# Chunk pass: start-up loads of later x chunks, router, output weights and gate bias are reordered, part of them into the first pair's interleaved plan

A Trainium2 kernel in Tile, reviewed for correctness before it was run.

## The reference

~~~python
import numpy as np
import jax
import jax.numpy as jnp
def _softmax(x, axis=-1):
    return jax.nn.softmax(x, axis=axis)
def _gelu(x):
    return jax.nn.gelu(x, approximate=True)
def _silu(x):
    return jax.nn.silu(x)
def _sigmoid(x):
    return jax.nn.sigmoid(x)
def _layernorm(x, axis=-1, eps=1e-05):
    m = jnp.mean(x, axis=axis, keepdims=True)
    v = jnp.var(x, axis=axis, keepdims=True)
    return (x - m) / jnp.sqrt(v + eps)
def _scatter_add(tgt, idx, src, axis=0):
    return tgt.at[idx].add(src)
def _segment_sum(src, seg, n):
    return jax.ops.segment_sum(src, seg, n)
kernel_name = 'mk_adaln_d1_jaxref_r4_e2a5cf'
def setup_inputs(seed: int=0):
    np.random.seed(seed)
    _w = jnp.asarray
    def _L0_attn_setup():
        import jax, jax.numpy as jnp
        import numpy as np
        D = 256
        H = 16
        DH = 64
        K = 4
        C = H * DH
        def _causal_conv(x, w, b):
            y = jax.lax.conv_general_dilated(x, w, window_strides=(1,), padding=[(K - 1, 0)], feature_group_count=C, dimension_numbers=('NCH', 'OIH', 'NCH'))
            return y + b[None, :, None]
        key = jax.random.key(seed)
        ks = jax.random.split(key, 16)
        s = 0.02
        w = lambda k, shape: jax.random.normal(k, shape, jnp.float32) * s
        return {'hidden_states': jax.random.normal(ks[0], (4, 512, D), jnp.float32), 'Wq': w(ks[1], (C, D)), 'Wk': w(ks[2], (C, D)), 'Wv': w(ks[3], (C, D)), 'Wa': w(ks[4], (H, D)), 'ba': jnp.zeros((H,), jnp.float32), 'Wb': w(ks[5], (H, D)), 'bb': jnp.zeros((H,), jnp.float32), 'conv_q_w': w(ks[6], (C, 1, K)), 'conv_q_b': jnp.zeros((C,), jnp.float32), 'conv_k_w': w(ks[7], (C, 1, K)), 'conv_k_b': jnp.zeros((C,), jnp.float32), 'conv_v_w': w(ks[8], (C, 1, K)), 'conv_v_b': jnp.zeros((C,), jnp.float32), 'Wg': w(ks[9], (C, D)), 'bg': jnp.zeros((C,), jnp.float32), 'Wo': w(ks[10], (D, C))}
    _L0_attn_in = _L0_attn_setup()
    def _L0_ffn_setup():
        import jax, jax.numpy as jnp
        import numpy as np
        S, B, H, F, E, K = (512, 2, 256, 512, 8, 2)
        def _moe_forward(hidden_states, router_w, w1, b1, w2, b2):
            s, b, h = hidden_states.shape
            T = s * b
            x = hidden_states.reshape(T, h)
            logits = jnp.einsum('th,eh->te', x, router_w)
            topk_logits, topk_idx = jax.lax.top_k(logits, K)
            probs = jax.nn.softmax(topk_logits, axis=-1)
            combine = jnp.zeros((T, E), dtype=x.dtype)
            combine = combine.at[jnp.arange(T)[:, None], topk_idx].add(probs.astype(x.dtype))
            hmid = jnp.einsum('th,efh->etf', x, w1) + b1[:, None, :]
            hmid = jax.nn.gelu(hmid, approximate=False)
            y = jnp.einsum('etf,ehf->eth', hmid, w2) + b2[:, None, :]
            out = jnp.einsum('eth,te->th', y, combine)
            return out.reshape(s, b, h)
        key = jax.random.key(seed)
        ks = jax.random.split(key, 6)
        std = 0.02
        return {'hidden_states': jax.random.normal(ks[0], (S, B, H), dtype=jnp.float32), 'router_w': jax.random.normal(ks[1], (E, H), dtype=jnp.float32) * std, 'w1': jax.random.normal(ks[2], (E, F, H), dtype=jnp.float32) * (1.0 / np.sqrt(H)), 'b1': jnp.zeros((E, F), dtype=jnp.float32), 'w2': jax.random.normal(ks[3], (E, H, F), dtype=jnp.float32) * (1.0 / np.sqrt(F)), 'b2': jnp.zeros((E, H), dtype=jnp.float32)}
    _L0_ffn_in = _L0_ffn_setup()
    _L0_c = _w((lambda *s: np.random.randn(*s).astype(np.float32) * 0.05)(4, 256))
    _L0_wmod = _w((lambda *s: np.random.randn(*s).astype(np.float32) * 0.05)(256, 6 * 256) * 256 ** (-0.5))
    _d = {'L0_attn_hidden_states': _L0_attn_in['hidden_states'], 'L0_attn_Wq': _L0_attn_in['Wq'], 'L0_attn_Wk': _L0_attn_in['Wk'], 'L0_attn_Wv': _L0_attn_in['Wv'], 'L0_attn_Wa': _L0_attn_in['Wa'], 'L0_attn_ba': _L0_attn_in['ba'], 'L0_attn_Wb': _L0_attn_in['Wb'], 'L0_attn_bb': _L0_attn_in['bb'], 'L0_attn_conv_q_w': _L0_attn_in['conv_q_w'], 'L0_attn_conv_q_b': _L0_attn_in['conv_q_b'], 'L0_attn_conv_k_w': _L0_attn_in['conv_k_w'], 'L0_attn_conv_k_b': _L0_attn_in['conv_k_b'], 'L0_attn_conv_v_w': _L0_attn_in['conv_v_w'], 'L0_attn_conv_v_b': _L0_attn_in['conv_v_b'], 'L0_attn_Wg': _L0_attn_in['Wg'], 'L0_attn_bg': _L0_attn_in['bg'], 'L0_attn_Wo': _L0_attn_in['Wo'], 'L0_ffn_router_w': _L0_ffn_in['router_w'], 'L0_ffn_w1': _L0_ffn_in['w1'], 'L0_ffn_b1': _L0_ffn_in['b1'], 'L0_ffn_w2': _L0_ffn_in['w2'], 'L0_ffn_b2': _L0_ffn_in['b2'], 'L0_c': _L0_c, 'L0_wmod': _L0_wmod}
    _x0 = _d['L0_attn_hidden_states']
    _d['L0_attn_hidden_states'] = jax.random.normal(jax.random.fold_in(jax.random.key(seed), 1), (4, 1024, 256), dtype=_x0.dtype)
    del _x0
    return _d
def reference(L0_attn_hidden_states, L0_attn_Wq, L0_attn_Wk, L0_attn_Wv, L0_attn_Wa, L0_attn_ba, L0_attn_Wb, L0_attn_bb, L0_attn_conv_q_w, L0_attn_conv_q_b, L0_attn_conv_k_w, L0_attn_conv_k_b, L0_attn_conv_v_w, L0_attn_conv_v_b, L0_attn_Wg, L0_attn_bg, L0_attn_Wo, L0_ffn_router_w, L0_ffn_w1, L0_ffn_b1, L0_ffn_w2, L0_ffn_b2, L0_c, L0_wmod):
    def _L0_attn_ref(hidden_states, Wq, Wk, Wv, Wa, ba, Wb, bb, conv_q_w, conv_q_b, conv_k_w, conv_k_b, conv_v_w, conv_v_b, Wg, bg, Wo):
        import jax, jax.numpy as jnp
        import numpy as np
        D = 256
        H = 16
        DH = 64
        K = 4
        C = H * DH
        def _causal_conv(x, w, b):
            y = jax.lax.conv_general_dilated(x, w, window_strides=(1,), padding=[(K - 1, 0)], feature_group_count=C, dimension_numbers=('NCH', 'OIH', 'NCH'))
            return y + b[None, :, None]
        B, T, _ = hidden_states.shape
        q = jnp.einsum('btd,cd->bct', hidden_states, Wq)
        k = jnp.einsum('btd,cd->bct', hidden_states, Wk)
        v = jnp.einsum('btd,cd->bct', hidden_states, Wv)
        q = jax.nn.silu(_causal_conv(q, conv_q_w, conv_q_b))
        k = jax.nn.silu(_causal_conv(k, conv_k_w, conv_k_b))
        v = jax.nn.silu(_causal_conv(v, conv_v_w, conv_v_b))
        q = q.transpose(0, 2, 1).reshape(B, T, H, DH)
        k = k.transpose(0, 2, 1).reshape(B, T, H, DH)
        v = v.transpose(0, 2, 1).reshape(B, T, H, DH)
        k = k / jnp.maximum(jnp.linalg.norm(k, axis=-1, keepdims=True), 1e-12)
        alpha = jax.nn.sigmoid(jnp.einsum('btd,hd->bth', hidden_states, Wa) + ba)
        beta = jax.nn.sigmoid(jnp.einsum('btd,hd->bth', hidden_states, Wb) + bb)
        def step(S, xs):
            kt, vt, qt, at, bt = xs
            v_old = jnp.einsum('bhij,bhj->bhi', S, kt)
            upd = vt - at[..., None] * v_old
            dS = upd[..., :, None] * kt[..., None, :]
            S = jnp.clip(at[..., None, None] * S + bt[..., None, None] * dS, -5.0, 5.0)
            ot = jnp.einsum('bhij,bhj->bhi', S, qt)
            return (S, ot)
        S0 = jnp.zeros((B, H, DH, DH), hidden_states.dtype)
        xs = (k.transpose(1, 0, 2, 3), v.transpose(1, 0, 2, 3), q.transpose(1, 0, 2, 3), alpha.transpose(1, 0, 2), beta.transpose(1, 0, 2))
        _, ys = jax.lax.scan(step, S0, xs)
        y = ys.transpose(1, 0, 2, 3).reshape(B, T, C)
        g = jax.nn.silu(jnp.einsum('btd,cd->btc', hidden_states, Wg) + bg)
        y = y * g
        out = jnp.einsum('btc,dc->btd', y, Wo)
        return out
    def _L0_ffn_ref(hidden_states, router_w, w1, b1, w2, b2):
        import jax, jax.numpy as jnp
        import numpy as np
        S, B, H, F, E, K = (512, 2, 256, 512, 8, 2)
        def _moe_forward(hidden_states, router_w, w1, b1, w2, b2):
            s, b, h = hidden_states.shape
            T = s * b
            x = hidden_states.reshape(T, h)
            logits = jnp.einsum('th,eh->te', x, router_w)
            topk_logits, topk_idx = jax.lax.top_k(logits, K)
            probs = jax.nn.softmax(topk_logits, axis=-1)
            combine = jnp.zeros((T, E), dtype=x.dtype)
            combine = combine.at[jnp.arange(T)[:, None], topk_idx].add(probs.astype(x.dtype))
            hmid = jnp.einsum('th,efh->etf', x, w1) + b1[:, None, :]
            hmid = jax.nn.gelu(hmid, approximate=False)
            y = jnp.einsum('etf,ehf->eth', hmid, w2) + b2[:, None, :]
            out = jnp.einsum('eth,te->th', y, combine)
            return out.reshape(s, b, h)
        return _moe_forward(hidden_states, router_w, w1, b1, w2, b2)
    x = L0_attn_hidden_states
    mod = (_silu(L0_c) @ L0_wmod).reshape(L0_c.shape[0], 6, 1, -1)
    sa, ca, ga, sb, cb, gb = (mod[:, 0], mod[:, 1], mod[:, 2], mod[:, 3], mod[:, 4], mod[:, 5])
    ga = (2 * (ga >= 0) - 1) * jnp.maximum(jnp.abs(ga), 0.25)
    gb = (2 * (gb >= 0) - 1) * jnp.maximum(jnp.abs(gb), 0.25)
    h = _layernorm(x, axis=-1) * (1 + ca) + sa
    x = x + ga * _L0_attn_ref(h, L0_attn_Wq, L0_attn_Wk, L0_attn_Wv, L0_attn_Wa, L0_attn_ba, L0_attn_Wb, L0_attn_bb, L0_attn_conv_q_w, L0_attn_conv_q_b, L0_attn_conv_k_w, L0_attn_conv_k_b, L0_attn_conv_v_w, L0_attn_conv_v_b, L0_attn_Wg, L0_attn_bg, L0_attn_Wo)
    h = _layernorm(x, axis=-1) * (1 + cb) + sb
    x = x + gb * _L0_ffn_ref(h, L0_ffn_router_w, L0_ffn_w1, L0_ffn_b1, L0_ffn_w2, L0_ffn_b2)
    return x
_drawn_inputs = setup_inputs
def setup_inputs(seed=0):
    import zlib
    import numpy as np
    out = dict(_drawn_inputs(seed))
    spreads = {'L0_attn_ba': (0.0, 0.8),
     'L0_attn_bb': (0.0, 0.8),
     'L0_attn_conv_q_b': (0.0, 0.8),
     'L0_attn_conv_k_b': (0.0, 0.8),
     'L0_attn_conv_v_b': (0.0, 0.8),
     'L0_attn_bg': (0.0, 0.8),
     'L0_ffn_b1': (0.0, 0.66),
     'L0_ffn_b2': (0.0, 0.452)}
    factors = {'L0_attn_Wq': 8.0,
     'L0_attn_Wk': 8.0,
     'L0_attn_Wv': 8.0,
     'L0_attn_Wa': 8.0,
     'L0_attn_Wb': 8.0,
     'L0_attn_conv_q_w': 8.0,
     'L0_attn_conv_k_w': 8.0,
     'L0_attn_conv_v_w': 8.0,
     'L0_attn_Wg': 8.0,
     'L0_attn_Wo': 8.0}
    for name, (base, spread) in spreads.items():
        noise = np.random.default_rng([zlib.crc32(name.encode()), seed]).standard_normal(out[name].shape)
        drawn = base * np.exp(spread * noise) if base else spread * noise
        out[name] = jnp.asarray(drawn.astype(out[name].dtype))
    for name, factor in factors.items():
        out[name] = (out[name] * factor).astype(out[name].dtype)
    return out
~~~

## The kernel before

This version passed the check below.

Parts that the change does not touch are left out, as marked.

~~~python
from contextlib import ExitStack
import concourse.bass as bass
import concourse.tile as tile
from concourse import mybir
from concourse._compat import with_exitstack
F32 = mybir.dt.float32
I32 = mybir.dt.int32
U32 = mybir.dt.uint32
AF = mybir.ActivationFunctionType
ALU = mybir.AluOpType
AX = mybir.AxisListType
PSUM = bass.MemoryType.PSUM
B, D, C, NH, DH, KC = 4, 256, 1024, 16, 64, 4
HP = NH // 2
TC, TH, TE = 32, 16, 8
TP = 2 * TC
BL = 256
NE, NF = 8, 512
P = 128
RW = D + 8
TOK, DIF, FIRST, WHO = D, D + 1, D + 2, D + 4
CLIP = 5.0
SAFE = 4.99
SILU_MIN = -0.28
DOUBTS = 32
LN_EPS = 1e-5
NORM_EPS = 1e-12
GATE_MIN = 0.25
PLAN = "dccckklkblckzldkclkkckkkllknlldvvccvckckccckkkbkkkdccnvkkbccbkvcckdckkkkvccvvcczvbcnckkkccckrvrkrhtttcxrrhtttcvrrcctcchvrzhccvvzcnctsxttchtcvztsbcctrtchctrcrtctvcnnvrzsccscctvtscvscvsvccscttvvtsvc"
_C = {}
# ... lines 31 to 36 left out
C_COLS = _at
C_SHORT = P + NE
def apart(tc, later, earlier):
    tc.declare_no_dep(later.ins, earlier.ins, reason="rows of different tokens or places")
def behind(tc, later, *earlier):
    for one in earlier:
        tc.add_manual_dep(
            later.ins,
            one.ins.name,
            mybir.DependencyInfo(mybir.DependencyClass.Sync, mybir.DependencyReason.DATA),
            reason="rows written there",
        )
def by_batch(outside, rows):
    for h in range(2):
        for b in range(B):
            n, m = (h * B + b) * TH, (b * 2 + h) * TH
            yield outside[n : n + TH], rows[m : m + TH]
def modulation(tc, a, modt, run, modc=None):
    nc = tc.nc
    first = 6 - modt.shape[1]
    CA, GA, CB, GB = 1 - first, 2 - first, 4 - first, 5 - first
    n = P // (B * run)
    with tc.tile_pool(name="m_sb", bufs=1) as mp, tc.tile_pool(
        name="m_ps", bufs=2, space=PSUM
    ) as mps:
        wmod = mp.tile([P, 2, 6 * D], F32, name="wmod")
        nc.scalar.dma_start(wmod, a["wmod"])
        cT = mp.tile([P, 2, B], F32, name="cT")
        nc.sync.dma_start(cT, a["cT"])
        scT = mp.tile([P, 2, B], F32, name="scT")
        nc.scalar.activation(scT, cT, AF.Silu)
        scB = mp.tile([P, 2, n, B, run], F32, name="scB")
# ... lines 69 to 74 left out
        if modc is not None:
            ps = mps.tile([P, 2, 2, B], F32, name="ps_modc")
# ... lines 77 to 88 left out
        for g in range(first // 2, 3):
            ps = mps.tile([P, 512], F32, name="ps_mod")
# ... lines 91 to 101 left out
        for m in (GA, GB):
            sgn = mp.tile([P, D], F32, name=f"sgn{m}")
            nc.vector.tensor_scalar(sgn, modt[:, m], 0.0, 2.0, ALU.is_ge, ALU.mult)
            mag = mp.tile([P, D], F32, name=f"mag{m}")
# ... lines 106 to 111 left out
def layernorm(nc, modt, eps):
    def norm_mod(pool, x, shift, scale, name, eng=None):
        eng = eng or nc.vector
        st = pool.tile([P, 6], F32, name=f"{name}_st")
        nc.vector.bn_stats(st, x)
        mv = pool.tile([P, 2], F32, name=f"{name}_mv")
        nc.vector.bn_aggr(mv, st)
        rs = pool.tile([P, 1], F32, name=f"{name}_rs")
        nc.scalar.activation(rs, mv[:, 1:2], AF.Sqrt, bias=eps)
        nc.vector.reciprocal(rs, rs)
        h = pool.tile([P, D], F32, name=f"{name}_h")
        nc.vector.tensor_scalar(h, x, mv[:, 0:1], rs, ALU.subtract, ALU.mult)
        eng.tensor_tensor(h, h, modt[:, scale], ALU.mult)
        eng.tensor_tensor(h, h, modt[:, shift], ALU.add)
        return h
    return norm_mod
@with_exitstack
def adaln_block(ctx: ExitStack, tc: tile.TileContext, a: dict, out: bass.AP):
    nc = tc.nc
    nch = a["x"].shape[0]
    x1_dram = nc.dram_tensor("x1_scratch", [nch, P, D], F32, kind="Internal").ap()
    cst = ctx.enter_context(tc.tile_pool(name="cst", bufs=1))
    consts = cst.tile([P, C_SHORT], F32, name="consts")
    nc.sync.dma_start(consts, a["consts"][:, :C_SHORT])
    con = {k: consts[:, lo:hi] for k, (lo, hi) in _C.items() if hi <= C_SHORT}
    ones = cst.tile([P, P], F32, name="ones")
    nc.vector.memset(ones, 1.0)
    eps = cst.tile([P, 1], F32, name="eps")
    nc.vector.memset(eps, LN_EPS)
    modt = cst.tile([P, 4, D], F32, name="modt")
    modc = cst.tile([P, 2, 2, B], F32, name="modc")
    norm_mod = layernorm(nc, modt, eps)
    n_safe = cst.tile([1, 3], I32, name="n_safe")
# ... lines 145 to 147 left out
    with tc.tile_pool(name="n_ps", bufs=1, space=PSUM) as pp:
        ps = pp.tile([1, 1], F32, name="ps_ok")
# ... lines 150 to 164 left out
class Routes:
    def __init__(self, nc, pool, nch, con, ones, modt):
        self.room = nch * P + BL
        dram = lambda name, shape: nc.dram_tensor(name, shape, F32, kind="Internal").ap()
# ... lines 169 to 172 left out
        self.spare = pool.tile([1, 1], F32, name="spare_main")
        self.next = pool.tile([P, NE], F32, name="next")
        nc.vector.tensor_scalar(self.next, con["iota8"], float(self.room), None, ALU.mult)
        self.before = pool.tile([P, P], F32, name="before")
        nc.vector.tensor_tensor_scan(self.before, ones, con["ident"], 0.0, ALU.mult, ALU.add)
        nc.vector.tensor_tensor(self.before, self.before, con["ident"], ALU.subtract)
        self.zero = pool.tile([P, RW], F32, name="zero_row")
        nc.gpsimd.memset(self.zero, 0.0)
        nc.gpsimd.memset(self.zero[:, TOK : TOK + 1], float(nch * P))
        toks = pool.tile([P, 4], F32, name="toks")
# ... lines 183 to 188 left out
        self.h = [pool.tile([P, RW], F32, name=f"row_h{i}") for i in range(2)]
# ... lines 190 to 193 left out
        self.of = pool.tile([P, self.nb], F32, name="of_all")
        self.pad = pool.tile([P, 2, self.nb], F32, name="pad_all")
        self.ok = pool.tile([P, 2], F32, name="ok")
        self.nc, self.pool, self.nch, self.iota8 = nc, pool, nch, con["iota8"]
        self.sent = []
        self.peak = pool.tile([P, 2, 1 + nch * TC], F32, name="peak")
# ... lines 200 to 202 left out
        self.free = pool.tile([P, 2, NE], F32, name="free")
        nc.gpsimd.memset(self.free, -1.0)
    def plan(self, room):
        nc, pool, nch, iota8 = self.nc, self.pool, self.nch, self.iota8
        NB = self.nb
        NJ = nch * P // BL
        OVER = 1.0 / BL
# ... lines 210 to 269 left out
        table = pool.tile([1, NB, 2], I32, name="table")
# ... lines 271 to 291 left out
def chunks(ctx, tc, a, nch, con, ones, modt, modc, x1_dram, rt, out):
    nc = tc.nc
    GA, SB, CB, GB = range(4)
    ident, iota8 = con["ident"], con["iota8"]
    npair = nch // 2
    wp = ctx.enter_context(tc.tile_pool(name="c_w", bufs=1))
    bp = ctx.enter_context(tc.tile_pool(name="c_buf", bufs=1))
    s1 = ctx.enter_context(tc.tile_pool(name="c_one", bufs=1))
    s2 = ctx.enter_context(tc.tile_pool(name="c_two", bufs=2))
    s3 = ctx.enter_context(tc.tile_pool(name="c_thr", bufs=3))
    ps_c = ctx.enter_context(tc.tile_pool(name="c_psc", bufs=3, space=PSUM))
    ps_s = ctx.enter_context(tc.tile_pool(name="c_pss", bufs=1, space=PSUM))
    ps_g = ctx.enter_context(tc.tile_pool(name="c_psg", bufs=3, space=PSUM))
    E = mybir.EngineType
    ctx.enter_context(tc.manual_schedule(engines={E.PE, E.DVE, E.Activation, E.Pool}))
    is_open, done = {}, set()
    def take(pool, shape, name, tag=None, bufs=1, **more):
# ... lines 309 to 313 left out
        return pool.tile(shape, F32, name=name, tag=tag, **more)
    def close(*tags):
        for tag in tags:
            is_open[tag] -= 1
            assert is_open[tag] >= 0, tag
    def need(*what):
        assert done.issuperset(what), what
    banks = [0]
    def bank(shape, name):
        banks[0] += 1
        return ps_g.tile(shape, F32, name=name, tag="g")
    half_p = lambda p: slice(p * 64, p * 64 + 64)
    quads = [slice(b * 32, b * 32 + 32) for b in range(B)]
    def weight(name, shape, eng):
        t = wp.tile(list(shape), F32, name=f"w_{name}")
        eng.dma_start(t, a[name])
        return t
    QC, KK, VC = 0, 1, 2
    x_of = {}
    def load_x(c, eng=nc.sync):
        x_of[c] = take(s3, [P, D], "x", bufs=9)
        for there, here in by_batch(a["x"][c], x_of[c]):
            eng.dma_start(here, there)
    def load_kq(hp):
        w = s3.tile([P, 2, 2, P], F32, name="w_kq")
        for x, i in ((KK, 0), (QC, 1)):
            nc.sync.dma_start(w[:, :, i], a["w_qkv"][:, :, x, hp])
        return w
    def load_v(hp):
        w = s3.tile([P, 2, P], F32, name="w_v", bufs=3)
        nc.sync.dma_start(w, a["w_qkv"][:, :, VC, hp])
        wg = s3.tile([P, 2, P], F32, name="w_gt", bufs=4)
        for p in range(2):
            nc.sync.dma_start(wg[:, :, half_p(p)], a["w_g"][:, :, p, hp * DH : (hp + 1) * DH])
        return w, wg
    w_next, v_next = [], []
    wmod = take(s2, [P, 2, 6 * D], "wmod", tag="kq", bufs=2)
    nc.scalar.dma_start(wmod[:, :, : 2 * D], a["wmod"][:, :, : 2 * D])
    few = take(s1, [P, 2 * P + 4 * B], "cond", tag="o", padded_shape=[P, 2 * HP * DH])
    cT, scT = [few[:, x * 2 * B : (x + 1) * 2 * B].rearrange("p (c b) -> p c b", c=2) for x in range(2)]
    scB = few[:, 4 * B :].rearrange("p (c b t) -> p c b t", c=2, b=B)
    nc.sync.dma_start(cT, a["cT"])
    for c, eng in enumerate((nc.sync, nc.scalar)):
        load_x(c, eng)
    conv = weight("conv", (P, 3, HP, KC + 1), nc.scalar)
    nc.scalar.dma_start(wmod[:, :, 2 * D :], a["wmod"][:, :, 2 * D :])
    w_next += [load_kq(0), load_kq(1)]
    w_ab = weight("w_ab", (P, 2, 2 * NH), nc.sync).rearrange("x c (s h p) -> x c s p h", s=2, p=2)
    b_ab = wp.tile([P, 2 * NH], F32, name="w_b_ab")
    nc.sync.dma_start(b_ab, a["b_ab"][0].partition_broadcast(P))
    b_ab = b_ab.rearrange("o (s h p) -> o s p h", s=2, p=2)
    v_next += [load_v(0), load_v(1)]
    rw = weight("router", (P, 2, NE), nc.sync)
    S = bp.tile([P, B, HP, DH], F32, name="S")
    nc.gpsimd.memset(S, 0.0)
    eye = bp.tile([P, TH * (TC + 1) + 1], F32, name="eye")
    nc.gpsimd.memset(eye, 0.0)
    nc.gpsimd.memset(eye[:, 0 :: TC + 1], 1.0)
    diag = lambda z: z.rearrange("p t s -> p (t s)")[:, 0 : TC * TC : TC + 1]
    zero = bp.tile([P, TC], F32, name="zero")
    nc.gpsimd.memset(zero, 0.0)
    root = bp.tile([P, TC], F32, name="root")
    nc.gpsimd.memset(root, -0.5)
    T_all = bp.tile([P, 4, TE * (TC + 1)], F32, name="T")
    nc.gpsimd.memset(T_all, 0.0)
    T = T_all.rearrange("p x y -> p (x y)")[:, : TC * TC].rearrange("p (s t) -> p s t", t=TC)
    T_blocks = T_all[:, :, : TE * TC].rearrange("p x (s t) -> p x s t", t=TC)
    T_diag = T_all.rearrange("p x y -> p (x y)")[:, : TC * TC : TC + 1]
    hT = [bp.tile([P, 2, 2, B, KC - 1 + TC], F32, name=f"hT{i}") for i in range(2)]
    nc.gpsimd.memset(hT[0][:, :, 0, :, : KC - 1], 0.0)
    def statistics(rows):
        n = len(rows)
        mv = take(s1, [P, n, 2], "mv", padded_shape=[P, 8, 2])
        for i, x in enumerate(rows):
            st = s1.tile([P, 6], F32, name="st")
# ... lines 389 to 411 left out
    def routing(chunks, hs):
        for (c, _), line in zip(chunks, hs):
# ... lines 414 to 421 left out
            for dc in range(2):
                nc.tensor.matmul(ps, lhsT=hT2[:, dc], rhs=rw[:, dc], start=(dc == 0), stop=(dc == 1))
            close("wA")
            lg = take(s1, [P, NE], "lg")
            nc.scalar.copy(lg, ps)
            yield
            top = s1.tile([P, NE], F32, name="top")
            idx = s1.tile([P, NE], U32, name="idx")
# ... lines 430 to 447 left out
            few = s1.tile([P, 4 + NE], F32, name="few")
# ... lines 449 to 469 left out
            at = s2.tile([P, 2], U32, name="at")
# ... lines 471 to 519 left out
    class Pair:
# ... lines 521 to 552 left out
        def decays(self):
# ... lines 554 to 586 left out
            twice = s1.tile([P, 2, 32], F32, name="a_twice")
# ... lines 588 to 628 left out
        def values(self):
# ... lines 630 to 632 left out
            for hp in range(HP):
# ... lines 634 to 654 left out
                nc.scalar.activation(
                    gate[:, hp].rearrange("p x b t -> p (x b t)"),
                    ps.rearrange("p y t -> p (y t)"),
                    AF.Silu,
                    bias=b_gt[:, hp : hp + 1],
                )
                yield
# ... lines 662 to 666 left out
        def rows_of_k(self):
# ... lines 668 to 670 left out
            for par in range(2):
                kend.append(take(s3, [P, HP, 2, DH], "kend", bufs=3))
                for x in range(2):
                    need(("kq", self.g))
# ... lines 675 to 697 left out
            k_t = s1.tile([P, 2, TC], F32, name="k_t")
# ... lines 699 to 703 left out
        def triangle(self):
# ... lines 705 to 708 left out
            for par in range(2):
                two = [bank([P, HP, 2, TC], "ps_kk") for _ in range(2)]
                at = banks[0]
                for hp in range(HP):
                    for p in range(2):
                        for b, q in enumerate(quads):
                            nc.tensor.matmul(
                                two[p][q, hp],
                                lhsT=kq[half_p(p), 0, hp, par, b],
                                rhs=kq[half_p(p), :, hp, par, b],
                                start=True,
                                stop=True,
# ... lines 721 to 738 left out
            A = A_all[:, :, : TH * TH].rearrange("p x (t s) -> p x t s", t=TH)
# ... lines 740 to 751 left out
            spread = s2.tile([P, 2, TC], F32, name="spread")
# ... lines 753 to 759 left out
            w_t = s1.tile([P, TC], F32, name="w_t")
            nc.vector.tensor_tensor(w_t, be, rk, ALU.mult)
            close("ab")
            wr = s1.tile([P, TC], F32, name="wr")
# ... lines 764 to 786 left out
            for x in range(2):
# ... lines 788 to 795 left out
                X = take(s1, [P, TE, TE], "X")
# ... lines 797 to 820 left out
            r_r = s1.tile([P, 32], F32, name="r_r")
# ... lines 822 to 831 left out
        def scaled(self):
# ... lines 833 to 841 left out
            for w in (1, 0):
                for par in range(2):
                    sc = take(s1, [P, HP, B, TC], "sc", tag=("kk", "kk_r")[par])
                    for p in range(2):
                        nc.sync.dma_start(
                            sc[half_p(p)].rearrange("q h b t -> q (h b t)"),
                            at_heads(g, w, p, par).partition_broadcast(DH),
                        )
# ... lines 850 to 853 left out
                    if w == 1:
                        last = take(s3, [P, B, HP], "last", bufs=3)
                        nc.gpsimd.tensor_copy(last.rearrange("q b h -> q h b"), sc[:, :, :, TC - 1])
                        self.last.append(last)
# ... lines 858 to 933 left out
    class Chunk:
        def __init__(self, pair, par):
            self.pair, self.par, self.c = pair, par, 2 * pair.g + par
        def passes(self, prev):
# ... lines 938 to 942 left out
            ps_z = [ps_c.tile([P, HP, DH], F32, name="ps_z", tag="c") for _ in range(2)]
            for hp in range(HP):
                for p in range(2):
                    nc.tensor.matmul(
                        ps_z[p][:, hp],
                        lhsT=v[hp // 2][half_p(p), hp % 2, par].rearrange("q b t -> q (b t)"),
                        rhs=ident[half_p(p), half_p(p)],
                        start=(hp == 0),
                        stop=False,
# ... lines 952 to 960 left out
            for hp in range(HP):
                for p in range(2):
                    for b, q in enumerate(quads):
                        nc.tensor.matmul(
                            ps_z[p][q, hp],
                            lhsT=kq[half_p(p), 0, hp, par, b],
                            rhs=S[half_p(p), b, hp],
                            start=False,
                            stop=True,
# ... lines 970 to 980 left out
            for p in range(2):
                ps = ps_c.tile([P, HP, DH], F32, name="ps_u", tag="c")
# ... lines 983 to 997 left out
            ps_o = [ps_c.tile([P, HP, DH], F32, name="ps_o", tag="c") for _ in range(2)]
            for hp in range(HP):
                for p in range(2):
                    for b, q in enumerate(quads):
                        nc.tensor.matmul(
                            ps_o[p][q, hp],
                            lhsT=kq[half_p(p), 1, hp, par, b],
                            rhs=S[half_p(p), b, hp],
                            start=(hp == 0),
                            stop=False,
# ... lines 1008 to 1014 left out
            def state(b2):
                ps = ps_s.tile([P, 2, HP, DH], F32, name="ps_s")
                for hp in range(HP):
                    for i in range(2):
                        for p in range(2):
                            q = quads[2 * b2 + i]
                            nc.tensor.matmul(
                                ps[half_p(p), i, hp],
                                lhsT=kend[q, hp, p],
                                rhs=u[q, hp, p],
# ... lines 1025 to 1088 left out
        def finish(self):
            c, x1 = self.c, self.pair.x[self.par]
            ps_w = bank([P, D], "ps_w")
            for hp in range(HP):
                nc.tensor.matmul(
                    ps_w,
                    lhsT=self.yT[:, hp].rearrange("q b t -> q (b t)"),
                    rhs=w_o[:, hp],
                    start=(hp == 0),
                    stop=(hp == HP - 1),
# ... lines 1099 to 1152 left out
    g_dram = nc.dram_tensor("g_scratch", [npair, 2, 32, B, TC], F32, kind="Internal").ap()
# ... lines 1154 to 1166 left out
    finished = []
    def work(streams, plan):
        for name in plan:
            if name in streams:
                next(streams[name], None)
        for left in streams.values():
            for _ in left:
                pass
    def preparing(pair):
        return dict(
            n=pair.rows(),
            r=pair.routes(),
# ... lines 1179 to 1202 left out
    def loads(first):
        for c in range(first, min(first + 2, nch)):
            load_x(c)
            yield
    def both_of(pair, prev):
# ... lines 1208 to 1216 left out
    def channels_modulation():
# ... lines 1218 to 1230 left out
        nc.vector.tensor_scalar_add(modc[:, :, 1], modc[:, :, 1], 1.0)
    def rows_modulation():
        nc.vector.tensor_copy(scB, scT.unsqueeze(3).to_broadcast([P, 2, B, TC]))
        yield
# ... lines 1235 to 1251 left out
            gate, sgn, mag = modt[:, m], tmp[:, i, 0], tmp[:, i, 1]
            nc.vector.tensor_scalar(sgn, gate, 0.0, 2.0, ALU.is_ge, ALU.mult)
            nc.vector.tensor_scalar(mag, gate, -1.0, None, ALU.mult)
            nc.vector.tensor_tensor(mag, mag, gate, ALU.max)
            yield
            nc.vector.tensor_scalar_max(mag, mag, GATE_MIN)
            nc.vector.scalar_tensor_tensor(gate, sgn, -1.0, mag, op0=ALU.add, op1=ALU.mult)
            yield
        close("yT")
        for there, here in by_batch(rt.tok_at, rt.tok):
            nc.sync.dma_start(here, there)
        for b in range(B):
            nc.sync.dma_start(rt.gates[b : b + 1], modt[b * 32 : b * 32 + 1, GB])
        nc.sync.dma_start(
            rt.rows[NE * rt.room :].rearrange("(s p) d -> p s d", p=P),
            rt.zero.unsqueeze(1).to_broadcast([P, BL // P, RW]),
        )
        yield
    for c in range(2, min(6, nch)):
        load_x(c)
    w_o = wp.tile([P, HP, D], F32, name="w_o")
    b_gt = wp.tile([P, HP], F32, name="b_gt")
    for p in range(2):
        for x in range(2):
            nc.sync.dma_start(
                w_o[half_p(p)].rearrange("q (h x) d -> q x h d", x=2)[:, x],
                a["w_o"][half_p(x), :, p],
            )
        nc.sync.dma_start(b_gt[half_p(p)], a["b_g"][0, p].rearrange("(h i) -> i h", i=DH))
    channels_modulation()
    now_x = [x_of.pop(par) for par in range(2)]
    stat = statistics(now_x)
    hs = [normed(x, stat(i), "ln1_h") for i, x in enumerate(now_x)]
    close("rs", "nm")
    to_channels(0, hs)
    halo(0)
    bias = wp.tile([P, 2, 2, 2, HP], F32, name="bias")
    for par in range(2):
        for s in range(2):
            nc.vector.tensor_copy(bias[:, s, :, par], b_ab[:, s])
    newer = [x_of.pop(2 + par) for par in range(2)] if npair > 1 else None
    now = Pair(0, now_x, newer, [])
    work(dict(b=rows_modulation(), **preparing(now)), PLAN)
    prev = None
    for g in range(npair):
        prev, passes, bounds = both_of(now, prev)
        streams = dict(l=now.below(), c=passes, b=bounds, x=loads(2 * g + 6), z=clears())
        after, finished[:] = list(finished), []
        if g + 1 < npair:
            x = newer
            newer = [x_of.pop(2 * g + 4 + par) for par in range(2)] if g + 2 < npair else None
            now = Pair(g + 1, x, newer, after)
            streams.update(preparing(now))
            work(streams, PLAN)
        else:
            sending = sent(after, nch - 2)
            for i, name in enumerate(name for name in PLAN if name in streams):
                next(streams[name], None)
                if i % 2:
                    next(sending, None)
            work(streams, "")
    bounds = prev.bounds()
    next(bounds)
# ... lines 1315 to 1325 left out
    ext = s1.tile([P, 2], F32, name="ext")
# ... lines 1327 to 1333 left out
def steps(ctx, tc, a, nch, ones, eps, x1_dram):
    nc = tc.nc
    SA, CA, GA = 0, 1, 2
    wp = ctx.enter_context(tc.tile_pool(name="a_w", bufs=1))
    scon = wp.tile([P, C_COLS], F32, name="scon")
    nc.sync.dma_start(scon, a["consts"])
    con = {k: scon[:, lo:hi] for k, (lo, hi) in _C.items()}
    ident, mask, bones, zw = con["ident"], con["mask"], con["bones"], con["zw"]
    modt = wp.tile([P, 6, D], F32, name="modn")
# ... lines 1343 to 1345 left out
    bp = ctx.enter_context(tc.tile_pool(name="a_buf", bufs=1))
    sp = ctx.enter_context(tc.tile_pool(name="a_tmp", bufs=1))
    rp = ctx.enter_context(tc.tile_pool(name="a_ring", bufs=2))
    ps_d = ctx.enter_context(tc.tile_pool(name="a_psd", bufs=2, space=PSUM))
    ps_p = ctx.enter_context(tc.tile_pool(name="a_psp", bufs=2, space=PSUM))
    ps_y = ctx.enter_context(tc.tile_pool(name="a_psy", bufs=1, space=PSUM))
    ps_k = ctx.enter_context(tc.tile_pool(name="a_psk", bufs=1, space=PSUM))
    ps_m = ctx.enter_context(tc.tile_pool(name="a_psm", bufs=2, space=PSUM))
    def weight(name, shape, eng):
        t = wp.tile(list(shape), F32, name=f"w_{name}")
        eng.dma_start(t, a[name])
        return t
    x_sb = [bp.tile([P, D], F32, name=f"x_sb{i}") for i in range(1)]
    w_ab = weight("w_ab", (P, 2, 2 * NH), nc.sync)
    w_bv = weight("w_bv", (P, 2, 2, HP), nc.sync)
    b_ab = weight("b_ab", (1, 2 * NH), nc.sync)
    b_bv = weight("b_bv", (1, 2, HP), nc.sync)
    conv = weight("conv", (P, 3, HP, KC + 1), nc.sync)
    selh = weight("selh", (NH, HP, P), nc.sync)
    w_qkv = weight("w_qkv", (P, 2, 3, HP, P), nc.scalar)
    w_g = weight("w_g", (P, 2, 2, HP * DH), nc.sync)
    b_g = weight("b_g", (1, 2, HP * DH), nc.sync)
    w_o = weight("w_o", (P, HP // 2, 2, D), nc.scalar)
    S = [bp.tile([P, HP, DH], F32, name=f"S{b}") for b in range(B)]
    aS = [bp.tile([P, HP, DH], F32, name=f"aS{b}") for b in range(B)]
    ext = bp.tile([P, 3, HP, B, KC - 1 + TC], F32, name="ext")
    kq = [bp.tile([P, TH + half, P], F32, name=f"kq{half}") for half in range(2)]
    kz = [bp.tile([P, TH, P], F32, name=f"kz{half}") for half in range(2)]
    abc = [bp.tile([P, HP, B, TC], F32, name=f"abc{i}") for i in range(1)]
    v2 = [bp.tile([P, 2, HP, DH], F32, name=f"v2_{i}") for i in range(1)]
    hT = [bp.tile([P, 2, 2, B * TH], F32, name=f"hT{i}") for i in range(1)]
# ... lines 1377 to 1382 left out
    def pre(i):
        h = norm_mod(sp, x_sb[i], SA, CA, "ln1")
        ps_h = ps_m.tile([P, 2, 2, B, TH], F32, name="ps_h", tag="m")
# ... lines 1386 to 1389 left out
        hbt = sp.tile([P, 2, B, TC], F32, name="hbt")
# ... lines 1391 to 1394 left out
        ps_s = ps_m.tile([P, 2 * NH], F32, name="ps_s", tag="m")
# ... lines 1396 to 1398 left out
        ab = sp.tile([P, 2, NH], F32, name="ab")
        nc.scalar.activation(ab.rearrange("p s h -> p (s h)"), ps_s, AF.Sigmoid)
        ps_v = ps_m.tile([P, 2, HP], F32, name="ps_bv", tag="m")
# ... lines 1402 to 1409 left out
        beta_r = sp.tile([P, 2, HP], F32, name="beta_r")
        nc.scalar.activation(beta_r, ps_v, AF.Sigmoid)
        nc.vector.tensor_copy(ext[:, :, :, :, : KC - 1], ext[:, :, :, :, TC:])
        act = sp.tile([P, 3, HP, B, TC], F32, name="act")
        for hp in range(HP):
            ps_q = ps_m.tile([P, 3, B, TC], F32, name="ps_q", tag="m")
# ... lines 1416 to 1441 left out
        vn = sp.tile([P, HP, 2, B, TH], F32, name="vn")
# ... lines 1443 to 1446 left out
        k2 = sp.tile([P, HP, B * TC], F32, name="k2", tag="k2")
# ... lines 1448 to 1450 left out
        ps_n = ps_m.tile([P, HP, 2], F32, name="ps_n", tag="m")
        for hp in range(HP):
            nc.tensor.matmul(ps_n[:, hp], lhsT=k2[:, hp], rhs=bones, start=True, stop=True)
        scl = sp.tile([P, 3, NH], F32, name="scl")
        nrm = sp.tile([P, NH], F32, name="nrm")
# ... lines 1456 to 1463 left out
        ps_t = ps_m.tile([NH, 3, P], F32, name="ps_t", tag="m")
        for s in range(3):
            nc.tensor.transpose(ps_t[:, s], scl[:, s], ident)
        sclT = sp.tile([NH, 3, P], F32, name="sclT")
        nc.scalar.copy(sclT, ps_t)
        ks = sp.tile([P, HP, B, TC], F32, name="ks", tag="k2")
        kn = sp.tile([P, HP, B, TC], F32, name="kn")
        for hp in range(HP):
            ps_b = ps_m.tile([P, 3, P], F32, name="ps_b", tag="m")
# ... lines 1473 to 1504 left out
        for half in range(2):
            ps_r = ps_m.tile([P, HP, DH], F32, name="ps_r", tag="m")
# ... lines 1507 to 1519 left out
    def gate_out(i, half, y):
        ps_g = ps_k.tile([P, HP * DH], F32, name="ps_g", tag="k")
        for p in range(2):
            o = ps_g[p * 64 : (p + 1) * 64]
            nc.tensor.matmul(o, lhsT=ones[:, :64], rhs=b_g[:, p], start=True, stop=False)
            for dc in range(2):
                nc.tensor.matmul(
# ... lines 1527 to 1532 left out
        g = sp.tile([P, HP * DH], F32, name="g")
        nc.scalar.activation(g, ps_g, AF.Silu)
        yg = sp.tile([P, HP * DH], F32, name="yg")
        nc.vector.tensor_tensor(yg, y, g, ALU.mult)
        ps_c = ps_k.tile([P, HP // 2, 2, 64], F32, name="ps_c", tag="k")
# ... lines 1538 to 1542 left out
    def post(i, x1_to, ygT):
        ps_o = ps_m.tile([P, D], F32, name="ps_o", tag="m")
        for h4 in range(HP // 2):
            for p in range(2):
                nc.tensor.matmul(
                    ps_o,
                    lhsT=ygT[:, h4, p].rearrange("p h n -> p (h n)"),
                    rhs=w_o[:, h4, p],
                    start=(h4 == 0 and p == 0),
                    stop=(h4 == HP // 2 - 1 and p == 1),
                )
        x1 = sp.tile([P, D], F32, name="x1")
        nc.vector.tensor_tensor(x1, ps_o, modt[:, GA], ALU.mult)
        nc.vector.tensor_tensor(x1, x1, x_sb[i], ALU.add)
        for there, here in by_batch(
            x1, x1_dram[bass.ds(x1_to, 1)].rearrange("c n d -> (c n) d")
        ):
            nc.sync.dma_start(here, there)
    def scan(i):
        ygT = sp.tile([P, HP // 2, 2, 2, 64], F32, name="ygT")
        y = None
        for s in range(TC + 1):
# ... lines 1565 to 1567 left out
            if s % 4 == 0 and not last:
                kdT = ps_k.tile([P, 4, P], F32, name="kdT", tag="k")
                for x in range(4):
                    nc.tensor.transpose(kdT[:, x], kz[half][:, t + x], ident)
                kd = rp.tile([P, 4, P], F32, name="kd", bufs=3)
                nc.scalar.copy(kd, kdT)
            pp = [ps_p.tile([P, HP * DH], F32, name="pp") for _ in range(2)]
            u = rp.tile([P, HP * DH], F32, name="u")
# ... lines 1576 to 1603 left out
            if not last:
                for b in range(B):
                    dd = ps_d.tile([P, HP, DH], F32, name="dd")
# ... lines 1607 to 1615 left out
            if s > 0:
                ty = (s - 1) % TH
                if ty == 0:
                    y = ps_y.tile([P, HP * DH], F32, name="y")
# ... lines 1620 to 1635 left out
class Doubts:
    def __init__(self, nc, pool, psum, nch, rt):
        self.nc, self.pool, self.psum, self.nch, self.rt = nc, pool, psum, nch, rt
    def parts(self):
        nc, nch, rt, peak = self.nc, self.nch, self.rt, self.rt.peak
        ok = rt.ok[:, 0:1]
        K = DOUBTS
        names = iter(range(100))
        new = lambda p, *shape, dtype=F32: self.pool.tile(
# ... lines 1645 to 1658 left out
        ps = self.psum.tile([P, D], F32, name="ps_yb")
# ... lines 1660 to 1676 left out
        nc.vector.tensor_tensor_scan(iota, step[:, :K], iota, 0.0, ALU.mult, ALU.add)
        here = new(P, K, nch)
        both(
            here,
            iota.unsqueeze(2).to_broadcast([P, K, nch]),
            rank.unsqueeze(1).to_broadcast([P, K, nch]),
# ... lines 1683 to 1691 left out
        lists = new(P, 2, K)
        both(part, here, from_c.unsqueeze(1).to_broadcast([P, K, nch]), ALU.mult)
        reduce(lists[:, 0], part, AX.X, ALU.add)
        yield
# ... lines 1696 to 1700 left out
        )
        both(part, here, start.unsqueeze(1).to_broadcast([P, K, nch]), ALU.mult)
        reduce(lists[:, 1], part, AX.X, ALU.add)
        yield
        ps = self.psum.tile([P, D], F32, name="ps_yb")
# ... lines 1706 to 1715 left out
        W = 2 * TC
# ... lines 1717 to 1721 left out
        ] + [(z, rt.g_dram[x].rearrange("p (c t) -> (p c) t", t=TC)) for x, z in enumerate(a_k)]
        for o, there in pieces:
            m = o.shape[1] // 2
            for w in range(2):
                nc.gpsimd.indirect_dma_start(
                    out=o[:, w * m : (w + 1) * m],
                    out_offset=None,
                    in_=there,
                    in_offset=bass.IndirectOffsetOnAxis(ap=at[:, w : w + 1], axis=0),
                )
# ... lines 1732 to 1768 left out
def block_of(ctx, tc, a, nch, con, rt, out, side):
    nc = tc.nc
    ident = con["ident"]
    NS = BL // P
    table = rt.table
    kp = ctx.enter_context(tc.tile_pool(name="b_keep", side=side, bufs=1))
    sp = ctx.enter_context(tc.tile_pool(name="b_sb", side=side, bufs=2))
    wp = ctx.enter_context(tc.tile_pool(name="b_w", side=side, bufs=4))
    ps_t = ctx.enter_context(tc.tile_pool(name="b_pst", bufs=2, space=PSUM))
    ps_h = ctx.enter_context(tc.tile_pool(name="b_psh", bufs=4, space=PSUM))
    ps_y = ctx.enter_context(tc.tile_pool(name="b_psy", bufs=2, space=PSUM))
    places = out.rearrange("c p d -> (c p) d")
    gates = kp.tile([P, B, D], F32, name="gates")
    for b in range(B):
        nc.sync.dma_start(gates[:, b], rt.gates[b].partition_broadcast(P))
    SP = [mybir.EngineType.SP]
    class Block:
        def __init__(self, i):
            self.i = i
        def load(self):
# ... lines 1789 to 1791 left out
            self.hb = wp.tile([P, NS, RW], F32, name="hb")
# ... lines 1793 to 1797 left out
            self.w1 = wp.tile([P, 2, NF], F32, name="w1")
            nc.sync.dma_start(self.w1, a["w1"][bass.ds(e, 1)].rearrange("o p c f -> (o p) c f"))
            self.w2 = wp.tile([P, 4, D], F32, name="w2")
            nc.sync.dma_start(self.w2, a["w2"][bass.ds(e, 1)].rearrange("o p c f -> (o p) c f"))
            self.b1 = wp.tile([P, 4], F32, name="b1")
            nc.sync.dma_start(self.b1, a["b1"][:, bass.ds(e, 1)].rearrange("p o c -> p (o c)"))
            self.b2 = wp.tile([P, D], F32, name="b2")
# ... lines 1805 to 1807 left out
        def turn(self):
            ps = ps_t.tile([P, 2, NS, P], F32, name="ps_t")
# ... lines 1810 to 1812 left out
            self.hT = sp.tile([P, 2, BL], F32, name="hT")
# ... lines 1814 to 1816 left out
        def places(self):
            hb, i = self.hb, self.i
            tanh = sp.tile([P, NS], F32, name="tanh")
            nc.scalar.activation(tanh, hb[:, :, DIF], AF.Tanh, scale=0.5)
            to = sp.tile([P, NS], F32, name="to")
# ... lines 1822 to 1824 left out
            self.at = sp.tile([P, NS], U32, name="at_b", bufs=4)
            nc.vector.tensor_tensor(self.at, to, hb[:, :, TOK], ALU.add)
            prob = sp.tile([P, NS], F32, name="prob")
# ... lines 1828 to 1831 left out
            self.share = sp.tile([P, NS, B], F32, name="share")
# ... lines 1833 to 1840 left out
        def opened(self):
            self.gate = sp.tile([P, NS, D], F32, name="gate")
# ... lines 1843 to 1850 left out
        def middle(self):
            self.hm = sp.tile([P, 4, BL], F32, name="hm")
            for fc in range(4):
                ps = ps_h.tile([P, BL], F32, name="ps_hm")
# ... lines 1855 to 1863 left out
            self.yb = sp.tile([P, NS, D], F32, name="yb", bufs=3)
        def result(self, s):
            ps = ps_y.tile([P, D], F32, name="ps_yb")
# ... lines 1867 to 1884 left out
def blocks(ctx, tc, a, nch, con, rt, out):
    nc = tc.nc
    NS, NB = BL // P, rt.main
    Block, ps_y = block_of(ctx, tc, a, nch, con, rt, out, "right")
    doubts = Doubts(nc, ctx.enter_context(tc.tile_pool(name="b_doubts", bufs=1)), ps_y, nch, rt)
    E = mybir.EngineType
# ... lines 1891 to 1900 left out
    for i, one in enumerate(todo):
# ... lines 1902 to 1908 left out
        one.gated(0)
        now = []
        for s in range(NS):
            now.append(one.result(s))
            behind(tc, now[-1], *put)
            if s == 0:
                one.gated(1)
        if i + 1 < NB:
            apart(tc, now[1], now[0])
            todo[i + 1].places()
        put = now
        next(checks, None)
    for _ in checks:
        pass
@with_exitstack
def rest(ctx, tc, a, nch, con, rt, out):
    Block, _ = block_of(ctx, tc, a, nch, con, rt, out, "right")
    put = []
    for i in range(rt.main, rt.nb):
# ... lines 1928 to 1932 left out
        one.opened()
        now = []
        for s in range(BL // P):
            one.gated(s)
            now.append(one.result(s))
            behind(tc, now[-1], *put)
        apart(tc, now[1], now[0])
        put = now
@with_exitstack
def experts(ctx, tc, a, nch, con, norm_mod, modt, x1_dram, out):
    nc = tc.nc
    SB, CB, GB = 1, 2, 3
    ident, iota8 = con["ident"], con["iota8"]
    nsub = min(4, nch)
    wp = ctx.enter_context(tc.tile_pool(name="e_w", bufs=1))
    sp = ctx.enter_context(tc.tile_pool(name="e_sb", bufs=2))
    ps_h = ctx.enter_context(tc.tile_pool(name="e_psh", bufs=3, space=PSUM))
    ps_y = ctx.enter_context(tc.tile_pool(name="e_psy", bufs=3, space=PSUM))
    ps_m = ctx.enter_context(tc.tile_pool(name="e_psm", bufs=2, space=PSUM))
    rw = wp.tile([P, 2, NE], F32, name="rw")
    nc.sync.dma_start(rw, a["router"])
    b1 = wp.tile([P, NE, 4], F32, name="b1")
    nc.sync.dma_start(b1, a["b1"])
    b2 = wp.tile([NE, D], F32, name="b2")
    nc.sync.dma_start(b2, a["b2"])
    w1, w2 = [], []
    for e in range(NE):
        w1.append(wp.tile([P, 2, NF], F32, name=f"w1_{e}"))
        nc.scalar.dma_start(w1[e], a["w1"][e])
        w2.append(wp.tile([P, 4, D], F32, name=f"w2_{e}"))
        nc.scalar.dma_start(w2[e], a["w2"][e])
    for g in range(nch // nsub):
        x1 = sp.tile([P, nsub, D], F32, name="x1e", bufs=3)
        nc.sync.dma_start(x1, x1_dram[g * nsub : (g + 1) * nsub].rearrange("c p d -> p c d"))
        h2T = sp.tile([P, 2, nsub, P], F32, name="h2T")
        comb = sp.tile([P, nsub, NE], F32, name="comb")
        combT = sp.tile([NE, nsub, P], F32, name="combT")
        acc = sp.tile([P, nsub, D], F32, name="acc")
        for c in range(nsub):
            h = norm_mod(sp, x1[:, c], SB, CB, "ln2")
            ps_t = ps_m.tile([P, 2, P], F32, name="ps_t2", tag="m")
# ... lines 1974 to 1976 left out
            ps_l = ps_m.tile([P, NE], F32, name="ps_l", tag="m")
            for dc in range(2):
                nc.tensor.matmul(
                    ps_l, lhsT=h2T[:, dc, c], rhs=rw[:, dc], start=(dc == 0), stop=(dc == 1)
                )
            lg = sp.tile([P, NE], F32, name="lg")
            nc.vector.tensor_copy(lg, ps_l)
            top = sp.tile([P, NE], F32, name="top")
            idx = sp.tile([P, NE], U32, name="idx")
            nc.vector.max_with_indices(top, idx, lg)
            idf = sp.tile([P, 2], F32, name="idf")
            nc.vector.tensor_copy(idf, idx[:, 0:2])
            dif = sp.tile([P, 2], F32, name="dif")
            nc.vector.tensor_tensor(dif[:, 0:1], top[:, 0:1], top[:, 1:2], ALU.subtract)
            nc.vector.tensor_tensor(dif[:, 1:2], top[:, 1:2], top[:, 0:1], ALU.subtract)
            prob = sp.tile([P, 2], F32, name="prob")
            nc.scalar.activation(prob, dif, AF.Sigmoid)
            one = sp.tile([P, 2, NE], F32, name="one")
# ... lines 1995 to 2000 left out
            ps_ct = ps_m.tile([NE, P], F32, name="ps_ct", tag="m")
            nc.tensor.transpose(ps_ct, comb[:, c], ident)
            nc.vector.tensor_copy(combT[:, c], ps_ct)
            ps_b = ps_m.tile([P, D], F32, name="ps_b2", tag="m")
            nc.tensor.matmul(ps_b, lhsT=combT[:, c], rhs=b2, start=True, stop=True)
            nc.vector.tensor_copy(acc[:, c], ps_b)
        for e in range(NE):
            hm = sp.tile([P, 4, nsub, P], F32, name="hm")
            for fc in range(4):
                ps = ps_h.tile([P, nsub * P], F32, name="ps_hm")
# ... lines 2011 to 2021 left out
            for c in range(nsub):
                ps = ps_y.tile([P, D], F32, name="ps_ye")
# ... lines 2024 to 2033 left out
        for c in range(nsub):
            for there, here in by_batch(out[g * nsub + c], x1[:, c]):
                nc.sync.dma_start(there, here)
def _constants():
    import numpy as np
# ... lines 2039 to 2060 left out
def _layout(i):
# ... lines 2062 to 2090 left out
    )
    r["b_g"] = g("L0_attn_bg").reshape(1, HP, 2, DH).transpose(0, 2, 1, 3).reshape(1, 2, -1)
    r["w_o"] = (
        g("L0_attn_Wo").T.reshape(HP // 2, 2, 2, DH, D).transpose(1, 3, 0, 2, 4)
        .reshape(P, HP // 2, 2, D)
    )
    r["router"] = rows(g("L0_ffn_router_w").T)
    r["w1"] = g("L0_ffn_w1").transpose(0, 2, 1).reshape(NE, 2, P, NF).transpose(0, 2, 1, 3)
    r["w2"] = g("L0_ffn_w2").transpose(0, 2, 1).reshape(NE, 4, P, D).transpose(0, 2, 1, 3)
    r["b1"] = g("L0_ffn_b1").reshape(NE, 4, P).transpose(2, 0, 1)
    r["b2"] = g("L0_ffn_b2")
    return {k: np.ascontiguousarray(v) for k, v in r.items()}
def kernel(**inputs):
    import concourse.bacc as _bacc
# ... lines 2105 to 2107 left out
    aps = {
        k: nc.dram_tensor(f"in_{k}", v.shape, mybir.dt.from_np(v.dtype), kind="ExternalInput").ap()
        for k, v in arrays.items()
    }
    nch = arrays["x"].shape[0]
    out = nc.dram_tensor("out_0", (nch, P, D), F32, kind="ExternalOutput").ap()
    with tile.TileContext(nc) as tc:
        adaln_block(tc, aps, out)
    r = _run(nc, [{f"in_{k}": v for k, v in arrays.items()}], core_ids=[0])
    got = r.results[0]["out_0"]
    return got.reshape(nch, 2, B, TH, D).transpose(2, 0, 1, 3, 4).reshape(B, nch * TC, D)
~~~

## The change

The first pair should not wait behind loads that it does not need yet. The x tiles of chunks 2 to 5 are still taken up front, but their transfers, together with the router and output-projection weights, move into a generator that runs as stream `c` of the first `work` call, where that letter was idle. The small gate bias is loaded earlier, next to the other biases. `load_x` is split so that taking a tile and filling it can happen at different times.

~~~diff
--- before.py
+++ after.py
@@ -331,9 +331,11 @@
     QC, KK, VC = 0, 1, 2
     x_of = {}
     def load_x(c, eng=nc.sync):
         x_of[c] = take(s3, [P, D], "x", bufs=9)
-        for there, here in by_batch(a["x"][c], x_of[c]):
+        fill_x(c, x_of[c], eng)
+    def fill_x(c, x, eng):
+        for there, here in by_batch(a["x"][c], x):
             eng.dma_start(here, there)
     def load_kq(hp):
         w = s3.tile([P, 2, 2, P], F32, name="w_kq")
         for x, i in ((KK, 0), (QC, 1)):
@@ -361,10 +363,13 @@
     w_ab = weight("w_ab", (P, 2, 2 * NH), nc.sync).rearrange("x c (s h p) -> x c s p h", s=2, p=2)
     b_ab = wp.tile([P, 2 * NH], F32, name="w_b_ab")
     nc.sync.dma_start(b_ab, a["b_ab"][0].partition_broadcast(P))
     b_ab = b_ab.rearrange("o (s h p) -> o s p h", s=2, p=2)
+    b_gt = wp.tile([P, HP], F32, name="b_gt")
+    for p in range(2):
+        nc.sync.dma_start(b_gt[half_p(p)], a["b_g"][0, p].rearrange("(h i) -> i h", i=DH))
     v_next += [load_v(0), load_v(1)]
-    rw = weight("router", (P, 2, NE), nc.sync)
+    rw = wp.tile([P, 2, NE], F32, name="w_router")
     S = bp.tile([P, B, HP, DH], F32, name="S")
     nc.gpsimd.memset(S, 0.0)
     eye = bp.tile([P, TH * (TC + 1) + 1], F32, name="eye")
     nc.gpsimd.memset(eye, 0.0)
@@ -1266,19 +1271,25 @@
             rt.rows[NE * rt.room :].rearrange("(s p) d -> p s d", p=P),
             rt.zero.unsqueeze(1).to_broadcast([P, BL // P, RW]),
         )
         yield
+    w_o = wp.tile([P, HP, D], F32, name="w_o")
     for c in range(2, min(6, nch)):
-        load_x(c)
-    w_o = wp.tile([P, HP, D], F32, name="w_o")
-    b_gt = wp.tile([P, HP], F32, name="b_gt")
-    for p in range(2):
-        for x in range(2):
-            nc.sync.dma_start(
-                w_o[half_p(p)].rearrange("q (h x) d -> q x h d", x=2)[:, x],
-                a["w_o"][half_p(x), :, p],
-            )
-        nc.sync.dma_start(b_gt[half_p(p)], a["b_g"][0, p].rearrange("(h i) -> i h", i=DH))
+        x_of[c] = take(s3, [P, D], "x", bufs=9)
+    unread = list(x_of.items())[2:]
+    def later_loads():
+        for c, x in unread:
+            fill_x(c, x, nc.sync)
+            yield
+        nc.sync.dma_start(rw, a["router"])
+        for p in range(2):
+            for x in range(2):
+                nc.sync.dma_start(
+                    w_o[half_p(p)].rearrange("q (h x) d -> q x h d", x=2)[:, x],
+                    a["w_o"][half_p(x), :, p],
+                )
+        yield
+    late = later_loads()
     channels_modulation()
     now_x = [x_of.pop(par) for par in range(2)]
     stat = statistics(now_x)
     hs = [normed(x, stat(i), "ln1_h") for i, x in enumerate(now_x)]
@@ -1290,9 +1301,9 @@
         for s in range(2):
             nc.vector.tensor_copy(bias[:, s, :, par], b_ab[:, s])
     newer = [x_of.pop(2 + par) for par in range(2)] if npair > 1 else None
     now = Pair(0, now_x, newer, [])
-    work(dict(b=rows_modulation(), **preparing(now)), PLAN)
+    work(dict(b=rows_modulation(), c=late, **preparing(now)), PLAN)
     prev = None
     for g in range(npair):
         prev, passes, bounds = both_of(now, prev)
         streams = dict(l=now.below(), c=passes, b=bounds, x=loads(2 * g + 6), z=clears())
~~~

## The check

The check is the build for the chip, then a run in the instruction-level simulator with its race detector on. The run must end, and the outputs must be finite and agree with the reference within bounds. The ways it can end:

A. it passes
B. a data race: two accesses to the same memory (SBUF, PSUM or DRAM) that nothing orders, a PSUM bank conflict among them
C. a semaphore race: a wait that different increments can meet, or an increment or clear that is not ordered with a wait and can change what the wait sees
D. deadlock or hang: instructions wait on each other for ever, whether the build finds the cycle, the simulator stops, or the run times out
E. NaN or inf turns up in an output or on the way
F. wrong values: finite, but they differ from the reference by more than the check allows
G. a read of memory that was never written or still holds another tile's data, or an access out of bounds
H. the build refuses the kernel: no space, an operand or instruction that the hardware rules do not allow, or a check of the builder such as low-precision accumulation
I. the chip stops the program with an error

## The review, before the run

**x tiles filled after they are handed out (least trusted place).** `newer = [x_of.pop(2 + par) ...]` now passes two tiles to `Pair(0, ...)` before anything has written them. A read traced before the fill would be a read of unwritten memory.

The fill order follows from PLAN, which starts `dccckklkblckzldkclkkckkkllkn`. The first five calls of stream `c` are at indices 1, 2, 3, 10 and 16. These fill chunks 2, 3, 4 and 5, then load router plus `w_o`.

The stream that normalizes the next pair's rows is `n=pair.rows()`, and its first letter is at index 27. Both tiles it needs were filled at indices 1 and 2. Generators run nothing until their first `next`, so building `preparing(now)` reads nothing.

Only `d` at index 0 precedes the first fill. `decays` appears to work from pair 0's channel-layout `hT`, `w_ab` and `bias`, not from `newer`. The bodies of `Pair.__init__` and `decays` are partly hidden, and that is the remaining doubt. The eager work before `work` (`statistics(now_x)`, `normed`, `to_channels(0, hs)`, `halo(0)`) uses chunks 0 and 1 only.

**Which tiles `unread` holds.** `list(x_of.items())[2:]` is evaluated before any pop. Insertion order is 0, 1 (from the `load_x(c, eng)` loop) and then 2 to 5, so the slice is chunks 2 to 5. With nch = 32, `min(6, nch)` is 6. The list keeps the tile objects, so popping 2 and 3 from `x_of` does not lose them. Chunks 4 and 5 stay in `x_of` for `x_of.pop(2 * g + 4 + par)`.

**Slots of tag `x`.** There are nine. First writes still run 0, 1, 2, 3, 4, 5, and `loads(2 * g + 6)` starts with 6 only after the first `work` has drained every stream. The `take` calls have the same count and order as before, so the open-tile assertion sees the same numbers. None of the six start-up fills waits for a slot.

**`rw` and `w_o`.** Both are written at the fifth `c` (index 16). `rw` is read in `routing`, driven by `r`, which first appears far later. Pair 0 also has `after` = `[]`, so it should have nothing to route. `w_o` is read in `finish`, which belongs to the passes from g = 0 onward, after the first `work` returns. Even a short plan would be covered by the drain `for _ in left`.

**`b_gt`.** It is written earlier than before with the same access patterns, and read as a bias in `values`. `half_p` is already defined above it.

**Ordering of DMA and compute.** All moved transfers remain `nc.sync`. SP is not in `manual_schedule`'s engine set, and the tile framework supplies the semaphores. The Trainium skill's "DMA: Bandwidth & Descriptors" says a shared queue does not order dependent transfers, but here each consumer is a compute engine waiting on completion. No `declare_no_dep` covers these tiles.

**Deadlock.** The moved DMAs read kernel inputs and write fresh slots, so they wait on no compute of their own. They may queue behind a `load_kq` waiting for a `w_kq` slot. That wait is released by PE work traced earlier, which does not need x2 to x5, `rw` or `w_o`. Program order is a valid order for all queues.

**Stream keys.** `dict(b=..., c=late, **preparing(now))` would raise an error if `preparing` had a `c`. The later loop builds `c=passes` and then calls `streams.update(preparing(now))`, which would overwrite the passes if it did. So there is no clash.

**Space, shapes and names.** `wp` holds the same tiles in the same shapes. `w_router` keeps its name and its `[P, 2, NE]` shape. The `w_o` rearrangement and both loops over p and x are unchanged. `fill_x` is defined before `load_x` is first called.

**Numerics and PSUM.** No arithmetic instruction, bank or accumulation flag changes.

Chances: A 0.90, B 0.01, C 0.01, D 0.03, E 0.005, F 0.01, G 0.02, H 0.01, I 0.005.

Forecast: A.

## The result

The version passed the check.

## An earlier try

An earlier version of this change read memory that it had not written, or went out of bounds:

~~~text
RuntimeError: Attempt to read data for sbuf tensor x_189 (id: 47) accessed memory that's uninitialized
~~~

From that version to this one:

~~~diff
--- before.py
+++ after.py
@@ -1269,20 +1269,21 @@
             nc.sync.dma_start(rt.gates[b : b + 1], modt[b * 32 : b * 32 + 1, GB])
         nc.sync.dma_start(
             rt.rows[NE * rt.room :].rearrange("(s p) d -> p s d", p=P),
             rt.zero.unsqueeze(1).to_broadcast([P, BL // P, RW]),
         )
         yield
     w_o = wp.tile([P, HP, D], F32, name="w_o")
     for c in range(2, min(6, nch)):
         x_of[c] = take(s3, [P, D], "x", bufs=9)
+    unread = list(x_of.items())[2:]
     def later_loads():
-        for c, x in list(x_of.items())[2:]:
+        for c, x in unread:
             fill_x(c, x, nc.sync)
             yield
         nc.sync.dma_start(rw, a["router"])
         for p in range(2):
             for x in range(2):
                 nc.sync.dma_start(
                     w_o[half_p(p)].rearrange("q (h x) d -> q x h d", x=2)[:, x],
                     a["w_o"][half_p(x), :, p],
                 )
~~~

## Why

The change splits taking an x tile from filling it. The four tiles for chunks 2 to 5 are taken in the loop with `x_of[c] = take(s3, [P, D], "x", bufs=9)`, and `later_loads()` fills them afterwards. Two things must hold: the generator must fill the right four tiles, and each fill must be traced before the first read of its tile.

**Which tiles are filled.** `unread = list(x_of.items())[2:]` stands outside the generator, right after the takes. At that moment `x_of` holds 0, 1, 2, 3, 4 and 5 in insertion order, so the slice keeps 2 to 5. The later pops for `now_x` (0 and 1) and `newer` (2 and 3) remove entries from the dictionary but not from `unread`.

The earlier try decides this point. It had `for c, x in list(x_of.items())[2:]:` inside the generator. A generator body does not run when the generator is made. It first runs at the first `next`, inside `work(dict(b=rows_modulation(), c=late, **preparing(now)), PLAN)`. By then four entries were gone and only 4 and 5 remained, so `[2:]` was empty and none of the four tiles was filled. The loop fell straight through to the router and `w_o` transfers. The tool reported `Attempt to read data for sbuf tensor x_189 (id: 47) accessed memory that's uninitialized`. The printed difference between that version and this one is the place of this one expression.

**When the tiles are filled.** PLAN begins `dccckklkblckzldkclkkckkkllkn`. The first five letters `c` stand at positions 1, 2, 3, 10 and 16, counted from 0. The first four calls fill chunks 2, 3, 4 and 5. The fifth issues the router and `w_o` transfers. The stream `n=pair.rows()` is first called at position 27, after chunks 2 and 3 have been filled. Chunks 4 and 5 are popped by `x_of.pop(2 * g + 4 + par)` only after the first `work` has returned. The pass confirms that no hidden line before those positions reads an unfilled tile. A plan with an `n` before the second `c` would be a suspect for the same error, but that was not run.

**Router and output weights.** `rw` is read by the matmul in `routing`, and `r` first occurs in PLAN long after position 16. `w_o` is read in `finish`, whose caller is not printed; the passes run in later `work` calls. The drain `for left in streams.values():` would finish the generator even if PLAN had too few `c` letters. That drain guards later `work` calls, not a reader that PLAN calls within the same one.

**Slots.** Tag `x` has nine slots. First writes still come in the order 0 to 5, and `loads(2 * g + 6)` adds 6 and 7 only in the next `work`. The order of `take` calls has not changed, and the six start-up tiles fit in the nine slots, so no start-up fill waits on a slot that a later reader must free.

**Transfers against readers.** The moved transfers stay on `nc.sync`, and Tile places waits for the dependency from each write to its later reads. No printed `apart` call names these tiles.

The evidence does not show which chunk `x_189` was, nor which instruction read it. It also does not show whether the new order saves any time.

## On a chip

The pass shows nothing about time, and no chip run is shown. The Trainium skill's "DMA: Bandwidth & Descriptors" says that only the full semaphore count shows that a transfer has landed and that sharing a queue does not order dependent transfers, so on the chip the moved loads rely on the waits that Tile emits.

## The review in hindsight

The forecast of A was right. The deciding step was "`list(x_of.items())[2:]` is evaluated before any pop": the review listed the keys at that moment and noted that the kept tile objects survive the pops. The earlier try failed because the same expression stood after the pops in run order.

The count of PLAN positions (the first five `c` at 1, 2, 3, 10 and 16, `n` at 27) closed the other half, that each fill is traced before its reader, as far as the printed lines go. The review also marked its doubt honestly, saying that hidden parts of `Pair.__init__` and `decays` might read the tiles early; the pass settles that.

One weakness is in ranking only. It named the hand-out of unfilled tiles as the least trusted place and put the moment of the slice second, though moving that one expression into the generator is enough to leave all four tiles unwritten. No step in the review is contradicted by the result.

## What to carry to other kernels

When loads are moved into a generator, check when each expression in its body is evaluated: the body runs at the first `next`, after any code that has since changed the lists or dictionaries it reads. When the container is drained before that point, take a snapshot outside the generator and before the first removal, and write out its contents at both moments. Then count the positions in the interleaving plan to check that every fill is traced before the first reader; a final drain does not help a reader within the same plan.
